# Rescheduling ScalarE's PSUM evacuations between the halving sums of the nucleus step

A Trainium2 kernel in raw Bass, reviewed for correctness before it was run.

## The reference

~~~python
import numpy as np
import jax
import jax.numpy as jnp
def _softmax(x, axis=-1):
    return jax.nn.softmax(x, axis=axis)
def _gelu(x):
    return jax.nn.gelu(x, approximate=True)
def _silu(x):
    return jax.nn.silu(x)
def _sigmoid(x):
    return jax.nn.sigmoid(x)
def _layernorm(x, axis=-1, eps=1e-05):
    m = jnp.mean(x, axis=axis, keepdims=True)
    v = jnp.var(x, axis=axis, keepdims=True)
    return (x - m) / jnp.sqrt(v + eps)
def _scatter_add(tgt, idx, src, axis=0):
    return tgt.at[idx].add(src)
def _segment_sum(src, seg, n):
    return jax.ops.segment_sum(src, seg, n)
kernel_name = 'mk_adj_preln_d4_adj_r2_b6d3b1'
def setup_inputs(seed: int=0):
    np.random.seed(seed)
    _w = jnp.asarray
    def _rec_inputs():
        import jax
        import jax.numpy as jnp
        _gk = jax.random.key(seed)
        x = -0.0002928 + 1 * jax.random.normal(jax.random.fold_in(_gk, 1), (2048, 512), jnp.float32)
        _a = jax.random.bernoulli(jax.random.fold_in(_gk, 2), 0.00390625, (2048, 2048))
        _a = jnp.logical_or(_a, jnp.swapaxes(_a, -1, -2))
        _a = jnp.logical_or(_a, jnp.eye(2048, dtype=bool))
        _af = _a.astype(jnp.float32)
        adj = _af
        return (x, adj)
    x, adj = _rec_inputs()
    def _L0_gnn_setup():
        import jax, jax.numpy as jnp
        import numpy as np
        N = 2048
        D_IN = 512
        H = 16
        DH = D_IN // H
        ALPHA = 0.2
        MASK_VAL = -65500.0
        key = jax.random.key(seed)
        ks = jax.random.split(key, 7)
        x = jax.random.normal(ks[0], (N, D_IN), dtype=jnp.float32)
        adj = jax.random.randint(ks[1], (N, N), 0, 2).astype(jnp.float32)
        s = 1.0 / np.sqrt(D_IN)
        W_seq = jax.random.normal(ks[2], (D_IN, D_IN), dtype=jnp.float32) * s
        a1 = jax.random.normal(ks[3], (DH,), dtype=jnp.float32) / np.sqrt(DH)
        a2 = jax.random.normal(ks[4], (DH,), dtype=jnp.float32) / np.sqrt(DH)
        W_out = jax.random.normal(ks[5], (D_IN, D_IN), dtype=jnp.float32) * s
        b_out = jax.random.normal(ks[6], (D_IN,), dtype=jnp.float32) * 0.01
        return {'x': x, 'adj': adj, 'W_seq': W_seq, 'a1': a1, 'a2': a2, 'W_out': W_out, 'b_out': b_out}
    _L0_gnn_all = _L0_gnn_setup()
    _L0_gnn_in = {k: v for k, v in _L0_gnn_all.items() if k in ('W_seq', 'a1', 'a2', 'W_out', 'b_out')}
    del _L0_gnn_all
    def _L1_gnn_setup():
        import jax, jax.numpy as jnp
        import numpy as np
        D_IN, D_ATTN, STEPS = (512, 64, 2)
        P_TOP, TAU, LN_EPS = (0.9, 1.0, 1e-05)
        N = 2048
        def _xavier(key, shape):
            fan_in, fan_out = (shape[0], shape[1])
            lim = jnp.sqrt(6.0 / (fan_in + fan_out))
            return jax.random.uniform(key, shape, jnp.float32, -lim, lim)
        def _adj_from_feats(Xa, W1, W2, W3):
            Q = Xa @ W1
            K = Xa @ W3
            logits = Q @ W2 @ K.T / TAU
            n = logits.shape[1]
            order = jnp.argsort(-logits, axis=1)
            vals = jnp.take_along_axis(logits, order, axis=1)
            probs = jax.nn.softmax(vals, axis=1)
            csum = jnp.cumsum(probs, axis=1)
            k_i = jnp.sum(csum < P_TOP, axis=1) + 1
            keep = jnp.arange(n)[None, :] < k_i[:, None]
            masked_sorted = jnp.where(keep, vals, -jnp.inf)
            rows = jnp.arange(n)[:, None]
            masked = jnp.full_like(logits, -jnp.inf).at[rows, order].set(masked_sorted)
            return jax.nn.softmax(masked, axis=1)
        key = jax.random.key(seed)
        ks = jax.random.split(key, 12)
        X = jax.random.normal(ks[0], (N, D_IN), jnp.float32)
        S = jax.random.uniform(ks[1], (N, N), jnp.float32)
        W1 = _xavier(ks[2], (D_IN, D_ATTN))
        W3 = _xavier(ks[3], (D_IN, D_ATTN))
        W2 = _xavier(ks[4], (D_ATTN, D_ATTN))
        U1_0 = _xavier(ks[5], (D_IN, D_IN))
        U1_1 = _xavier(ks[6], (D_IN, D_IN))
        U2_0 = _xavier(ks[7], (D_IN, D_IN))
        U2_1 = _xavier(ks[8], (D_IN, D_IN))
        gamma = jnp.ones((D_IN,), jnp.float32)
        beta = jnp.zeros((D_IN,), jnp.float32)
        return {'X': X, 'S': S, 'W1': W1, 'W2': W2, 'W3': W3, 'U1_0': U1_0, 'U1_1': U1_1, 'U2_0': U2_0, 'U2_1': U2_1, 'gamma': gamma, 'beta': beta}
    _L1_gnn_all = _L1_gnn_setup()
    _L1_gnn_in = {k: v for k, v in _L1_gnn_all.items() if k in ('W1', 'W2', 'W3', 'U1_0', 'U1_1', 'U2_0', 'U2_1', 'gamma', 'beta')}
    del _L1_gnn_all
    def _L2_gnn_setup():
        import jax, jax.numpy as jnp
        import numpy as np
        import math
        SENT_DIM = 512
        N_SENT = 2048
        key = jax.random.key(seed)
        ks = jax.random.split(key, 8)
        D = SENT_DIM
        s = 1.0 / math.sqrt(D)
        return {'sent_embed': jax.random.normal(ks[0], (N_SENT, D), dtype=jnp.float32), 'adj_tensor': jax.random.randint(ks[1], (N_SENT, N_SENT), 0, 2).astype(jnp.float32), 'W_q': jax.random.uniform(ks[2], (D, D), jnp.float32, -s, s), 'b_q': jax.random.uniform(ks[3], (D,), jnp.float32, -s, s), 'W_k': jax.random.uniform(ks[4], (D, D), jnp.float32, -s, s), 'b_k': jax.random.uniform(ks[5], (D,), jnp.float32, -s, s), 'W_v': jax.random.uniform(ks[6], (D, D), jnp.float32, -s, s), 'b_v': jax.random.uniform(ks[7], (D,), jnp.float32, -s, s)}
    _L2_gnn_all = _L2_gnn_setup()
    _L2_gnn_in = {k: v for k, v in _L2_gnn_all.items() if k in ('W_q', 'b_q', 'W_k', 'b_k', 'W_v', 'b_v')}
    del _L2_gnn_all
    def _L3_gnn_setup():
        import jax, jax.numpy as jnp
        import numpy as np
        ALPHA = 0.2
        NEG = -9000000000000000.0
        N, NFEAT, NHID, NHEADS = (2048, 512, 64, 8)
        EMB = NHID * NHEADS
        key = jax.random.key(seed)
        ks = jax.random.split(key, 16)
        x = jax.random.normal(ks[0], (N, NFEAT), dtype=jnp.float32)
        adj = (jax.random.uniform(ks[1], (N, N)) < 0.01).astype(jnp.float32)
        adj = jnp.maximum(adj, jnp.eye(N, dtype=jnp.float32))
        s = 0.05
        W = jax.random.normal(ks[2], (NHEADS, NFEAT, NHID), dtype=jnp.float32) * s
        a1 = jax.random.normal(ks[3], (NHEADS, NHID), dtype=jnp.float32) * s
        a2 = jax.random.normal(ks[4], (NHEADS, NHID), dtype=jnp.float32) * s
        W1 = jax.random.normal(ks[5], (EMB // 2, EMB), dtype=jnp.float32) * s
        b1 = jnp.zeros((EMB // 2,), dtype=jnp.float32)
        W2 = jax.random.normal(ks[6], (NFEAT // 4, EMB // 2), dtype=jnp.float32) * s
        b2 = jnp.zeros((NFEAT // 4,), dtype=jnp.float32)
        W3 = jax.random.normal(ks[7], (NFEAT // 2, NFEAT // 4), dtype=jnp.float32) * s
        b3 = jnp.zeros((NFEAT // 2,), dtype=jnp.float32)
        W4 = jax.random.normal(ks[8], (NFEAT, NFEAT // 2), dtype=jnp.float32) * s
        b4 = jnp.zeros((NFEAT,), dtype=jnp.float32)
        return {'x': x, 'adj': adj, 'W': W, 'a1': a1, 'a2': a2, 'W1': W1, 'b1': b1, 'W2': W2, 'b2': b2, 'W3': W3, 'b3': b3, 'W4': W4, 'b4': b4}
    _L3_gnn_all = _L3_gnn_setup()
    _L3_gnn_in = {k: v for k, v in _L3_gnn_all.items() if k in ('W', 'a1', 'a2', 'W1', 'b1', 'W2', 'b2', 'W3', 'b3', 'W4', 'b4')}
    del _L3_gnn_all
    return {'x': x, 'adj': adj, 'L0_gnn_W_seq': _L0_gnn_in['W_seq'], 'L0_gnn_a1': _L0_gnn_in['a1'], 'L0_gnn_a2': _L0_gnn_in['a2'], 'L0_gnn_W_out': _L0_gnn_in['W_out'], 'L0_gnn_b_out': _L0_gnn_in['b_out'], 'L1_gnn_W1': _L1_gnn_in['W1'], 'L1_gnn_W2': _L1_gnn_in['W2'], 'L1_gnn_W3': _L1_gnn_in['W3'], 'L1_gnn_U1_0': _L1_gnn_in['U1_0'], 'L1_gnn_U1_1': _L1_gnn_in['U1_1'], 'L1_gnn_U2_0': _L1_gnn_in['U2_0'], 'L1_gnn_U2_1': _L1_gnn_in['U2_1'], 'L1_gnn_gamma': _L1_gnn_in['gamma'], 'L1_gnn_beta': _L1_gnn_in['beta'], 'L2_gnn_W_q': _L2_gnn_in['W_q'], 'L2_gnn_b_q': _L2_gnn_in['b_q'], 'L2_gnn_W_k': _L2_gnn_in['W_k'], 'L2_gnn_b_k': _L2_gnn_in['b_k'], 'L2_gnn_W_v': _L2_gnn_in['W_v'], 'L2_gnn_b_v': _L2_gnn_in['b_v'], 'L3_gnn_W': _L3_gnn_in['W'], 'L3_gnn_a1': _L3_gnn_in['a1'], 'L3_gnn_a2': _L3_gnn_in['a2'], 'L3_gnn_W1': _L3_gnn_in['W1'], 'L3_gnn_b1': _L3_gnn_in['b1'], 'L3_gnn_W2': _L3_gnn_in['W2'], 'L3_gnn_b2': _L3_gnn_in['b2'], 'L3_gnn_W3': _L3_gnn_in['W3'], 'L3_gnn_b3': _L3_gnn_in['b3'], 'L3_gnn_W4': _L3_gnn_in['W4'], 'L3_gnn_b4': _L3_gnn_in['b4']}
def reference(x, adj, L0_gnn_W_seq, L0_gnn_a1, L0_gnn_a2, L0_gnn_W_out, L0_gnn_b_out, L1_gnn_W1, L1_gnn_W2, L1_gnn_W3, L1_gnn_U1_0, L1_gnn_U1_1, L1_gnn_U2_0, L1_gnn_U2_1, L1_gnn_gamma, L1_gnn_beta, L2_gnn_W_q, L2_gnn_b_q, L2_gnn_W_k, L2_gnn_b_k, L2_gnn_W_v, L2_gnn_b_v, L3_gnn_W, L3_gnn_a1, L3_gnn_a2, L3_gnn_W1, L3_gnn_b1, L3_gnn_W2, L3_gnn_b2, L3_gnn_W3, L3_gnn_b3, L3_gnn_W4, L3_gnn_b4):
    import jax
    import jax.numpy as jnp
    def _L0_gnn_ref(x, adj, W_seq, a1, a2, W_out, b_out):
        import jax, jax.numpy as jnp
        import numpy as np
        N = 2048
        D_IN = 512
        H = 16
        DH = D_IN // H
        ALPHA = 0.2
        MASK_VAL = -65500.0
        seq = (x @ W_seq).reshape(N, H, DH)
        score1 = jnp.einsum('nhd,d->hn', seq, a1)
        score2 = jnp.einsum('nhd,d->hn', seq, a2)
        scores = score1[:, :, None] + score2[:, None, :]
        scores = jax.nn.leaky_relu(scores, negative_slope=ALPHA)
        scores = scores + (1.0 - adj)[None, :, :] * MASK_VAL
        attn = jax.nn.softmax(scores, axis=-1)
        hidden = jnp.einsum('hij,jhd->ihd', attn, seq).reshape(N, D_IN)
        hidden = hidden @ W_out + b_out
        return jax.nn.elu(hidden)
    def _L1_gnn_ref(X, S, W1, W2, W3, U1_0, U1_1, U2_0, U2_1, gamma, beta):
        import jax, jax.numpy as jnp
        import numpy as np
        D_IN, D_ATTN, STEPS = (512, 64, 2)
        P_TOP, TAU, LN_EPS = (0.9, 1.0, 1e-05)
        N = 2048
        def _xavier(key, shape):
            fan_in, fan_out = (shape[0], shape[1])
            lim = jnp.sqrt(6.0 / (fan_in + fan_out))
            return jax.random.uniform(key, shape, jnp.float32, -lim, lim)
        def _adj_from_feats(Xa, W1, W2, W3):
            Q = Xa @ W1
            K = Xa @ W3
            logits = Q @ W2 @ K.T / TAU
            n = logits.shape[1]
            order = jnp.argsort(-logits, axis=1)
            vals = jnp.take_along_axis(logits, order, axis=1)
            probs = jax.nn.softmax(vals, axis=1)
            csum = jnp.cumsum(probs, axis=1)
            k_i = jnp.sum(csum < P_TOP, axis=1) + 1
            keep = jnp.arange(n)[None, :] < k_i[:, None]
            masked_sorted = jnp.where(keep, vals, -jnp.inf)
            rows = jnp.arange(n)[:, None]
            masked = jnp.full_like(logits, -jnp.inf).at[rows, order].set(masked_sorted)
            return jax.nn.softmax(masked, axis=1)
        n = X.shape[0]
        S = S + jnp.eye(n, dtype=X.dtype)
        R = S / jnp.clip(S.sum(axis=1, keepdims=True), 1e-12)
        Z = jnp.zeros_like(X)
        Xf, Xa = (X, X)
        U1s, U2s = ((U1_0, U1_1), (U2_0, U2_1))
        for s in range(STEPS):
            A = _adj_from_feats(Xa, W1, W2, W3)
            Xf = R @ Xf
            Xa = A @ Xa
            Z = Z + (Xf @ U1s[s] + Xa @ U2s[s])
        Y = X + Z
        mu = Y.mean(axis=-1, keepdims=True)
        var = Y.var(axis=-1, keepdims=True)
        return (Y - mu) * jax.lax.rsqrt(var + LN_EPS) * gamma + beta
    def _L2_gnn_ref(sent_embed, adj_tensor, W_q, b_q, W_k, b_k, W_v, b_v):
        import jax, jax.numpy as jnp
        import numpy as np
        import math
        SENT_DIM = 512
        N_SENT = 2048
        q = sent_embed @ W_q.T + b_q
        k = sent_embed @ W_k.T + b_k
        v = sent_embed @ W_v.T + b_v
        scale = 1.0 / math.sqrt(sent_embed.shape[-1])
        z = scale * (q @ k.T)
        spare_z = z * adj_tensor
        spare_z = jnp.where(spare_z == 0.0, jnp.asarray(-10000.0, spare_z.dtype), spare_z)
        attn = jax.nn.softmax(spare_z, axis=1)
        out = attn @ v
        return jax.nn.relu(out)
    def _L3_gnn_ref(x, adj, W, a1, a2, W1, b1, W2, b2, W3, b3, W4, b4):
        import jax, jax.numpy as jnp
        import numpy as np
        ALPHA = 0.2
        NEG = -9000000000000000.0
        N, NFEAT, NHID, NHEADS = (2048, 512, 64, 8)
        EMB = NHID * NHEADS
        Wh = jnp.einsum('nf,hfd->hnd', x, W)
        e_src = jnp.einsum('hnd,hd->hn', Wh, a1)
        e_dst = jnp.einsum('hnd,hd->hn', Wh, a2)
        e = jax.nn.leaky_relu(e_src[:, :, None] + e_dst[:, None, :], ALPHA)
        e = jnp.where(adj[None] > 0, e, NEG)
        att = jax.nn.softmax(e, axis=-1)
        h = jnp.einsum('hnm,hmd->hnd', att, Wh)
        h = jax.nn.elu(h)
        enc = jnp.transpose(h, (1, 0, 2)).reshape(x.shape[0], -1)
        out = jax.nn.relu(enc @ W1.T + b1)
        out = jax.nn.relu(out @ W2.T + b2)
        out = jax.nn.relu(out @ W3.T + b3)
        out = out @ W4.T + b4
        return out
    h = jnp.maximum(_layernorm(x, axis=-1), 0.0)
    x = x + _L0_gnn_ref(h, adj, L0_gnn_W_seq, L0_gnn_a1, L0_gnn_a2, L0_gnn_W_out, L0_gnn_b_out)
    h = jnp.maximum(_layernorm(x, axis=-1), 0.0)
    x = x + _L1_gnn_ref(h, adj, L1_gnn_W1, L1_gnn_W2, L1_gnn_W3, L1_gnn_U1_0, L1_gnn_U1_1, L1_gnn_U2_0, L1_gnn_U2_1, L1_gnn_gamma, L1_gnn_beta)
    h = jnp.maximum(_layernorm(x, axis=-1), 0.0)
    x = x + _L2_gnn_ref(h, adj, L2_gnn_W_q, L2_gnn_b_q, L2_gnn_W_k, L2_gnn_b_k, L2_gnn_W_v, L2_gnn_b_v)
    h = jnp.maximum(_layernorm(x, axis=-1), 0.0)
    x = x + _L3_gnn_ref(h, adj, L3_gnn_W, L3_gnn_a1, L3_gnn_a2, L3_gnn_W1, L3_gnn_b1, L3_gnn_W2, L3_gnn_b2, L3_gnn_W3, L3_gnn_b3, L3_gnn_W4, L3_gnn_b4)
    return x
_drawn_inputs = setup_inputs
def setup_inputs(seed=0):
    import zlib
    import numpy as np
    out = dict(_drawn_inputs(seed))
    spreads = {'L1_gnn_gamma': (1.0, 0.2),
     'L1_gnn_beta': (0.0, 0.1),
     'L3_gnn_b1': (0.0, 0.8),
     'L3_gnn_b2': (0.0, 0.674),
     'L3_gnn_b3': (0.0, 0.268),
     'L3_gnn_b4': (0.0, 0.1)}
    factors = {'L0_gnn_b_out': 3.574,
     'L2_gnn_W_q': 8.0,
     'L2_gnn_b_q': 31.228,
     'L2_gnn_W_k': 8.0,
     'L2_gnn_b_k': 64.0,
     'L2_gnn_b_v': 5.32,
     'L3_gnn_a1': 64.0,
     'L3_gnn_a2': 24.955}
    for name, (base, spread) in spreads.items():
        noise = np.random.default_rng([zlib.crc32(name.encode()), seed]).standard_normal(out[name].shape)
        drawn = base * np.exp(spread * noise) if base else spread * noise
        out[name] = jnp.asarray(drawn.astype(out[name].dtype))
    for name, factor in factors.items():
        out[name] = (out[name] * factor).astype(out[name].dtype)
    return out
~~~

## The kernel before

This version passed the check below.

Parts that the change does not touch are left out, as marked.

~~~python
import concourse.bass as bass
from concourse import mybir
import math
from contextlib import ExitStack, contextmanager
F32 = mybir.dt.float32
BF16 = mybir.dt.bfloat16
ALU = mybir.AluOpType
ACT = mybir.ActivationFunctionType
AX = mybir.AxisListType
RMAX = bass.bass_isa.ReduceOp.max
P = 128
N = 2048
D = 512
T = N // P
KD = D // P
BANK = 512
LN_EPS = 1e-5
TOP_EXPONENT = 76.0
SLOPE = 0.2
TOP_P = 0.9
DEPTH = 9.94
HALVINGS = 16
V_COLS = 1536
S_COLS = N - V_COLS
NOTHING = -10000.0
# ... lines 26 to 33 left out
class Core:
    WORDS = 53000
    def __init__(self, nc, ctx):
        self.nc, self.ctx = nc, ctx
        self.sb = ctx.enter_context(nc.sbuf_tensor("arena", [P, self.WORDS], F32))
        self.ps = ctx.enter_context(nc.psum_tensor("banks", [P, 8 * BANK], F32))
        self.at = 0
    def take(self, words, at=None):
        if at is not None:
            self.at = at
        a = self.at
# ... lines 45 to 49 left out
    def sem(self, name):
        self.sems.append(self.stack.enter_context(self.nc.semaphore(name)))
# ... lines 52 to 106 left out
def front(core, m, tag, x_dram, weights, loads=(), project=None, evac_dve=None, evac_act=None, banks=6,
          natural=None, prepare=None, pool_first=None, prepare_pe=None, act_own=False, dve_own=True):
    nc = core.nc
    sem = lambda n: core.sem(f"{tag}_{n}")
    X = core.take(T * D, m.ring).rearrange("p (t d) -> p t d", t=T)
# ... lines 112 to 119 left out
    TC = T // 4
    with nc.Block() as block:
# ... lines 122 to 130 left out
        def _(dve):
# ... lines 132 to 137 left out
            nc.vector.tensor_scalar_add(m.var[:, :], m.mv[:, :, 1], LN_EPS).then_inc(stats, 1)
            if prepare is not None:
                dve.wait_ge(w_in, 16 * len(weights))
                prepare(nc, dve, own)
# ... lines 142 to 146 left out
            dve.sem_inc(ht_ready, 2)
            if evac_dve is not None:
                dve.sem_inc(dve_out, 2)
            with dve.Fori(0, T // 2) as p:
                for u in range(2):
                    dve.wait_ge(t_done, p * 2 + (u + 1 + 2))
                    dve.wait_ge(mm_done, p * 2 + (u + 1))
                    nc.vector.tensor_copy(hT[:, u], core.bank(u).rearrange("p (k n) -> p k n", k=KD)) \
                        .then_inc(ht_ready, 1)
                if evac_dve is not None:
                    for u in range(2):
                        dve.wait_ge(mm_done, p * 2 + (u + 1 + 2))
                        evac_dve(nc, p * 2 + u, u).then_inc(dve_out, 1)
        @block.scalar
        def _(act):
            act.wait_ge(stats, 1)
            nc.scalar.activation(m.std[:, :], m.var[:, :], ACT.Sqrt).then_inc(root, 1)
            act.wait_ge(norm, 1)
            if evac_act is not None:
                act.sem_inc(act_out, 2)
            def normalise(t, u, ahead):
                act.wait_ge(t_done, ahead + 1)
                if natural is not None:
                    act.wait_ge(nat_out, ahead + 1)
                nc.scalar.activation(hs[:, u], tile(X, t), ACT.Relu, bias=cols(m.nmr, t, 1),
                                     scale=cols(m.rstd, t, 1)).then_inc(h_ready, 1)
            with act.Fori(0, T // 2) as p:
                for u in range(2):
                    normalise(p * 2 + u, u, p * 2 + u)
                if evac_act is not None:
                    for u in range(2):
                        act.wait_ge(mm_done, p * 2 + (u + 1 + 2))
                        evac_act(nc, p * 2 + u, u).then_inc(act_out, 1)
        @block.tensor
        def _(pe):
            pe.wait_ge(w_in, 16 * len(weights))
            if prepare is not None:
                pe.wait_ge(prep, 1)
            pe.sem_inc(t_done, 2)
            pe.sem_inc(mm_done, 2)
            with pe.Fori(0, T // 2) as p:
# ... lines 188 to 194 left out
                for u in range(2):
                    pe.wait_ge(ht_ready, p * 2 + (u + 1 + 2))
                    if evac_dve is not None:
                        pe.wait_ge(dve_out, p * 2 + (u + 1))
                    if evac_act is not None:
                        pe.wait_ge(act_out, p * 2 + (u + 1))
                    project(nc, hT[:, u], u).then_inc(mm_done, 1)
        @block.gpsimd
        def _(pool):
            if pool_first is not None:
                pool_first(nc, pool)
            if natural is not None:
                pool.sem_inc(nat_out, 2)
                with pool.Fori(0, T // 2) as p:
# ... lines 209 to 216 left out
def graph_attention(core, m, tag, heads, x_dram, adjT, w_dram, a1_dram, a2_dram, c_dram, degree):
    nc = core.nc
    H, DH = heads, D // heads
    m.adj_loads += 1
    W = core.take(KD * D, m.w).rearrange("p (k d) -> p k d", k=KD)
# ... lines 222 to 224 left out
    V = core.take(T * D, m.big_c).rearrange("p (t d) -> p t d", t=T)
# ... lines 226 to 228 left out
    S = core.take(T * 2 * H, m.free).rearrange("p (t h) -> p t h", t=T)
    G, FF = (core.take(T * H).rearrange("p (t h) -> p t h", t=T) for _ in range(2))
# ... lines 231 to 294 left out
    Q = 32
    IB = N // BANK
# ... lines 297 to 308 left out
    def heads_in_pairs(eng, head):
        head(0, 0, False)
        with eng.Fori(0, H // 2 - 1) as p:
            head(p * 2 + 1, 1, True)
            head(p * 2 + 2, 0, True)
        head(H - 1, 1, True)
    with nc.Block() as block:
        @block.sync
# ... lines 317 to 395 left out
        def _(pe):
# ... lines 397 to 405 left out
            def head(h, par, before):
                def products(jt, v):
                    pe.wait_ge(prob_done, h * T + (jt + 3))
                    pe.wait_ge(v_ready, h * T + (jt + 1))
                    for b in range(nb):
                        for i in range(IB):
                            last = nc.tensor.matmul(sums(par, b)[i * Q:(i + 1) * Q, :], Vs[:, v, b * Q:(b + 1) * Q],
                                                    Pt[:, v, i * BANK:(i + 1) * BANK], start=False, stop=False,
                                                    skip_group_check=True)
                    last.then_inc(mm_done, 1)
                pe.wait_ge(fin_done, h + 1)
                for b in range(nb):
                    nc.tensor.matmul(sums(par, b), m.zeros[:, 0:P], m.zeros[:, :], start=True, stop=False,
                                     skip_group_check=True)
                for jt in range(4):
                    products(jt, jt % 2)
# ... lines 422 to 434 left out
def mix_out(core, m, tag, hid, x_dram, w_dram, b_dram, y_dram):
    nc = core.nc
    sem = lambda n: core.sem(f"{tag}_{n}")
    X = core.take(T * D, m.ring).rearrange("p (t d) -> p t d", t=T)
    hs = core.take(2 * D).rearrange("p (u d) -> p u d", u=2)
    hT = core.take(2 * D).rearrange("p (u k n) -> p u k n", u=2, k=KD)
    W = core.take(KD * D, m.w).rearrange("p (k d) -> p k d", k=KD)
# ... lines 442 to 446 left out
    biased = sem("biased")
    with nc.Block() as block:
        @block.sync
        def _(sp):
            sp.dma_start(X[:, :, :], x_dram.rearrange("t p d -> p t d")).then_inc(loaded, 16)
            sp.dma_start(W[:, :, :], w_dram).then_inc(loaded, 16)
            sp.dma_start(b[:, :], b_dram).then_inc(loaded, 16)
            sp.sem_inc(stored, 32)
            with sp.Fori(0, T) as t:
                sp.wait_ge(o_ready, t + 1)
                sp.dma_start(rows(y_dram, t), tile(X, t)).then_inc(stored, 16)
            sp.wait_ge(stored, 16 * T + 32)
        @block.scalar
        def _(act):
            with act.Fori(0, T // 2) as p:
                for u in range(2):
                    act.wait_ge(t_done, p * 2 + (u + 1))
                    nc.scalar.activation(hs[:, u], tile(hid, p * 2 + u), ACT.Copy).then_inc(h_ready, 1)
                for u in range(2):
                    act.wait_ge(lo_ready, p * 2 + (u + 1))
                    nc.scalar.activation(ex[:, u], lo[:, u], ACT.Exp).then_inc(ex_ready, 1)
        @block.tensor
        def _(pe):
            pe.wait_ge(loaded, 48)
            pe.sem_inc(t_done, 2)
            pe.sem_inc(mm_done, 2)
            with pe.Fori(0, T // 2) as p:
                for u in range(2):
                    pe.wait_ge(h_ready, p * 2 + (u + 1))
                    pe.wait_ge(ht_ready, p * 2 + (u + 1))
                    for k in range(KD):
                        last = nc.tensor.transpose(core.bank(u)[:, k * P:(k + 1) * P],
                                                   hs[:, u, k * P:(k + 1) * P], m.ident[:, :])
                    last.then_inc(t_done, 1)
                for u in range(2):
                    pe.wait_ge(ht_ready, p * 2 + (u + 3))
                    pe.wait_ge(biased, p * 2 + (u + 1))
                    accumulate(nc, core.bank(2 + u), [(hT[:, u, k], W[:, k]) for k in range(KD)]).then_inc(mm_done, 1)
        @block.vector
        def _(dve):
            dve.sem_inc(ht_ready, 2)
            dve.sem_inc(biased, 2)
            dve.wait_ge(loaded, 48)
            with dve.Fori(0, T // 2) as p:
                for u in range(2):
                    dve.wait_ge(t_done, p * 2 + (u + 3))
                    dve.wait_ge(mm_done, p * 2 + (u + 1))
                    nc.vector.tensor_copy(hT[:, u], core.bank(u).rearrange("p (k n) -> p k n", k=KD)) \
                        .then_inc(ht_ready, 1)
                for u in range(2):
                    dve.wait_ge(mm_done, p * 2 + (u + 3))
                    nc.vector.tensor_tensor(yb[:, u], core.bank(2 + u), b[:, :], ALU.add).then_inc(biased, 1)
                    dve.wait_ge(biased, p * 2 + (u + 3))
                    nc.vector.tensor_scalar_min(lo[:, u], yb[:, u], 0.0).then_inc(lo_ready, 1)
                for u in range(2):
                    link = Chain(dve, vec, p * 2 + u)
                    dve.wait_ge(ex_ready, p * 2 + (u + 1))
                    link(nc.vector.scalar_tensor_tensor(o[:, u], yb[:, u], 0.0, ex[:, u], ALU.max, ALU.add))
                    nc.vector.scalar_tensor_tensor(tile(X, p * 2 + u), o[:, u], -1.0, tile(X, p * 2 + u),
                                                   ALU.add, ALU.add).then_inc(o_ready, 1)
def nucleus_front(core, m, x_dram, w1t_dram, w2_dram, w3_dram, h_dram):
    nc = core.nc
    A = W2N
    W3 = core.take(KD * A, m.w).rearrange("p (k a) -> p k a", k=KD)
    W12 = core.take(KD * A).rearrange("p (k a) -> p k a", k=KD)
    W1T, W2 = core.take(D), core.take(A)
    XA = core.take(T * D, m.big_b).rearrange("p (t d) -> p t d", t=T)
    KQ = core.take(2 * N, T * D).rearrange("p (s n) -> p s n", s=2)
    folded, stored = core.sem("nf_folded"), core.sem("nf_stored")
    def project(nc, hT, u):
        accumulate(nc, core.bank(2 + u)[0:A, 0:P], [(W3[:, k], hT[:, k]) for k in range(KD)])
        return accumulate(nc, core.bank(2 + u)[0:A, P:2 * P], [(W12[:, k], hT[:, k]) for k in range(KD)])
    def evac_dve(nc, t, u):
        return nc.vector.tensor_copy(KQ[0:A, :, bass.ds(t * P, P)],
                                     core.bank(2 + u)[0:A, 0:2 * P].rearrange("p (s n) -> p s n", s=2))
    fold_in = core.sem("nf_fold_loaded")
    with nc.Block() as block:
        @block.sync
        def _(sp):
            sp.dma_start(W1T[0:A, :], w1t_dram).then_inc(fold_in, 16)
            sp.dma_start(W2[0:A, :], w2_dram).then_inc(fold_in, 16)
        @block.tensor
        def _(pe):
            pe.wait_ge(fold_in, 32)
            for k in range(KD):
                last = nc.tensor.matmul(core.bank(6)[:, k * A:(k + 1) * A], W1T[0:A, k * P:(k + 1) * P], W2[0:A, :],
                                        start=True, stop=True)
            last.then_inc(folded, 1)
        @block.vector
        def _(dve):
            dve.wait_ge(folded, 1)
            nc.vector.tensor_copy(W12[:, :, :], core.bank(6)[:, 0:KD * A].rearrange("p (k a) -> p k a", k=KD))
    front(core, m, "nf", x_dram, [(W3[:, :, :], w3_dram)], project=project, evac_dve=evac_dve, natural=XA)
    with nc.Block() as block:
        @block.sync
        def _(sp):
            sp.dma_start(h_dram.rearrange("t p d -> p t d"), XA[:, :, :]).then_inc(stored, 16)
            sp.wait_ge(stored, 16)
    return XA, KQ, W3, W12
def tiles_ahead(eng, before, at):
    before(0, 0)
    with eng.Fori(0, T // 2 - 1) as p:
        before(p * 2 + 1, 1)
        at(p * 2, 0)
        before(p * 2 + 2, 0)
        at(p * 2 + 1, 1)
    before(T - 1, 1)
    at(T - 2, 0)
    at(T - 1, 1)
def nucleus_step(core, m, tag, XA, XF, KQ, adjT, xa_out, xf_out):
    nc = core.nc
    sem = lambda n: core.sem(f"{tag}_{n}")
    E = core.take(2 * N, m.ring).rearrange("p (u n) -> p u n", u=2)
    b = core.take(2 * N).rearrange("p (u n) -> p u n", u=2)
    A = core.take(N)
    AT = core.take(N).rearrange("p (t n) -> p t n", t=T)
    C = core.take(N + 4, m.big_c)
    adj = core.take(N).rearrange("p (t n) -> p t n", t=T)
    xas, xfs = core.take(D), core.take(D)
    ramp = core.take(S_COLS).bitcast(BF16).rearrange("p (u n) -> p u n", u=2)
    sign = core.take(S_COLS).bitcast(BF16).rearrange("p (u n) -> p u n", u=2)
    qs = core.take(P, m.free)
    small = core.take(32)
    mx, nmax, Z1, Z2, rest, goal, mid, got, r, s, q, above, rS = (small[:, 2 * n:2 * n + 2] for n in range(13))
    aim, low, high, all_, left, S = (small[:, n:n + 1] for n in range(26, 32))
    q_ready, l_done, max_done, nmax_ready, e_ready = (sem(n) for n in ("q", "logits", "max", "minus_max", "exp"))
    adj_in, r_done, a_ready, t_done, t_moved = (sem(n) for n in ("adj", "r_product", "nucleus", "turned", "turned_moved"))
    m_done, s_done, xa_ready, xa_stored, rs_ready = (sem(n) for n in ("a_product", "searched", "xa", "xa_stored", "a_sum"))
    xf_moved, xf_chain, xf_ready, xf_stored, vec = (sem(n) for n in ("xf_moved", "xf_sum", "xf", "xf_stored", "v_chain"))
    mid_ready, got_ready, acc_ready, ends_ready, gp = (sem(n) for n in (
        "mid", "v_sum", "s_sums", "interval", "g_chain"))
    G = 4
    NG = T // G
    lbank, rbank, mbank = core.bank(0, 4), core.bank(7), core.bank(6)
    HALF = HALVINGS // 2
    TURNS = {True: (1, 3, 11, 13), False: (0, 1, 6, 7)}
    ratio = lambda h: math.exp(DEPTH / 2 ** (h + 2))
    SLACK = 4e-6
    first_mid = lambda i: i * (2 * HALF + 1) + HALF + 2
    first_sum = lambda i: i * (2 * HALF) + HALF
    def rounds(eng, body):
        for i in range(2):
            body(i, i)
        with eng.Fori(0, (T - 4) // 2) as p:
            body(p * 2 + 2, 0)
            body(p * 2 + 3, 1)
        for i in range(T - 2, T):
            body(i, i % 2)
    fixed = lambda i, n: type(i) is int and i == n
    beyond = lambda i, n: type(i) is int and i >= n
    def halvings(i, u):
        for h in range(HALF):
            if fixed(i, T - 1):
                yield u, HALF + h, h
            else:
                yield u, HALF + h, 2 * h
                yield 1 - u, h, 2 * h + 1
    def halving_mid(i, n):
        return first_mid(i) + (n if fixed(i, T - 1) else n - 1)
    with nc.Block() as block:
        @block.sync
        def _(sp):
            def load(i, u):
                sp.wait_ge(r_done, i + 1)
                sp.dma_start(adj[:, :, :], adjT[:, :, bass.ds(i * P, P)].rearrange("t p n -> p t n")) \
                    .then_inc(adj_in, 16)
            def store(i, u):
                sp.wait_ge(xf_ready, i + 1)
                sp.dma_start(rows(xf_out, i), xfs[:, :]).then_inc(xf_stored, 16)
                sp.wait_ge(xa_ready, i + 2)
                sp.dma_start(rows(xa_out, i), xas[:, :]).then_inc(xa_stored, 16)
            sp.sem_inc(xf_stored, 16)
            sp.sem_inc(xa_stored, 16)
            tiles_ahead(sp, load, store)
            sp.wait_ge(xf_stored, 16 * (T + 1))
            sp.wait_ge(xa_stored, 16 * (T + 1))
        @block.tensor
        def _(pe):
            def logits(i):
                pe.wait_ge(q_ready, i + 1)
                if not fixed(i, 0):
                    pe.wait_ge(e_ready, i * 2)
                for c in range(N // BANK):
                    last = nc.tensor.matmul(core.bank(c), qs[0:W2N, :], KQ[0:W2N, 0, c * BANK:(c + 1) * BANK],
                                            start=True, stop=True)
                last.then_inc(l_done, 1)
            def r_product(i):
                pe.wait_ge(adj_in, i * 16 + 16)
                pe.wait_ge(xf_moved, i + 1)
                accumulate(nc, rbank, [(adj[:, jt], XF[:, jt]) for jt in range(T)]).then_inc(r_done, 1)
            def turn(i, groups):
                pe.wait_ge(a_ready, i + 1)
                for g in groups:
                    pe.wait_ge(t_moved, i * NG + (g + 1))
                    for c in range(G):
                        last = nc.tensor.transpose(core.bank(4 + g % 2)[:, c * P:(c + 1) * P],
                                                   A[:, (g * G + c) * P:(g * G + c + 1) * P], m.ident[:, :])
                    last.then_inc(t_done, 1)
            def a_product(i):
                pe.wait_ge(t_moved, i * NG + (NG + 2))
                pe.wait_ge(xa_ready, i + 1)
                accumulate(nc, mbank, [(AT[:, jt], XA[:, jt]) for jt in range(T)]).then_inc(m_done, 1)
            def body(i, u):
                if not beyond(i, T - 2):
                    logits(i + 2)
                if not fixed(i, 0):
                    turn(i - 1, range(NG // 2))
                r_product(i)
                if not fixed(i, 0):
                    turn(i - 1, range(NG // 2, NG))
                    a_product(i - 1)
            pe.sem_inc(l_done, 1)
            pe.sem_inc(r_done, 1)
            pe.sem_inc(m_done, 1)
            pe.sem_inc(t_done, 1)
            logits(0)
            logits(1)
            rounds(pe, body)
            turn(T - 1, range(NG))
            a_product(T - 1)
        @block.scalar
        def _(act):
            def query(i):
                act.wait_ge(l_done, i + 1)
                nc.scalar.activation(qs[0:W2N, :], KQ[0:W2N, 1, bass.ds(i * P, P)], ACT.Copy).then_inc(q_ready, 1)
            def exps(i, u):
                act.wait_ge(s_done, i + 1)
                act.wait_ge(nmax_ready, i + 1)
                for part, Z in ((slice(0, V_COLS), Z1), (slice(V_COLS, N), Z2)):
                    nc.scalar.activation(E[:, u, part], lbank[:, part], ACT.Exp, bias=nmax[:, u:u + 1],
                                         accum_out=Z[:, u:u + 1]).then_inc(e_ready, 1)
            def sums(u, mids):
                act.wait_ge(mid_ready, mids)
                for func, out, total in ((ACT.Relu, ramp, r), (ACT.Sign, sign, s)):
                    nc.scalar.activation(out[:, u, :], E[:, u, V_COLS:N], func, bias=mid[:, u:u + 1], scale=-1.0,
                                         accum_out=total[:, u:u + 1]).then_inc(acc_ready, 1)
            def move_xf(i):
                act.wait_ge(r_done, i + 2)
                act.wait_ge(xf_stored, i * 16 + 16)
                nc.scalar.activation(xfs[:, :], rbank, ACT.Copy).then_inc(xf_moved, 1)
            def move_turned(i, g):
                act.wait_ge(m_done, i + 1)
                act.wait_ge(t_done, i * NG + (g + 2))
                nc.scalar.activation(AT[:, g * G:(g + 1) * G, :],
                                     core.bank(4 + g % 2).rearrange("p (c n) -> p c n", c=G), ACT.Copy) \
                    .then_inc(t_moved, 1)
            def move_xa(i, u):
                act.wait_ge(m_done, i + 2)
                act.wait_ge(rs_ready, i + 1)
                act.wait_ge(xa_stored, i * 16 + 16)
                nc.scalar.activation(xas[:, :], mbank, ACT.Copy, scale=rS[:, u:u + 1]).then_inc(xa_ready, 1)
            def body(i, u):
                if not beyond(i, T - 2):
                    query(i + 2)
                many = not fixed(i, T - 1)
                for slot, h, n in halvings(i, u):
                    sums(slot, halving_mid(i, n))
                    if not fixed(i, 0) and n in TURNS[many]:
                        move_turned(i - 1, TURNS[many].index(n))
                    if n == 5 and not fixed(i, 0) and not fixed(i, 1):
                        move_xa(i - 2, u)
                if not beyond(i, T - 2):
                    exps(i + 2, u)
                move_xf(i)
            act.sem_inc(t_moved, 2)
            act.sem_inc(xf_moved, 1)
            act.sem_inc(xa_ready, 1)
            query(0)
            query(1)
            exps(0, 0)
            for h in range(HALF):
                sums(0, h + 1)
            exps(1, 1)
            rounds(act, body)
            move_xa(T - 2, T % 2)
            for g in range(NG):
                move_turned(T - 1, g)
            move_xa(T - 1, (T - 1) % 2)
        @block.gpsimd
        def _(pool):
            def start(i, u):
                c = slice(u, u + 1)
                pool.wait_ge(e_ready, i * 2 + 2)
                nc.gpsimd.tensor_tensor(goal[:, c], Z1[:, c], Z2[:, c], ALU.add).then_inc(gp, 1)
                pool.wait_ge(gp, 1)
                nc.gpsimd.tensor_scalar(mid[:, c], goal[:, c], 0.0, math.exp(-DEPTH / 2), ALU.mult, ALU.add) \
                    .then_inc(gp, 1)
                pool.wait_ge(gp, 2)
                nc.gpsimd.tensor_scalar(goal[:, c], goal[:, c], TOP_P, None, ALU.mult).then_inc(gp, 1)
                pool.wait_ge(gp, 3)
                nc.gpsimd.tensor_tensor(rest[:, c], goal[:, c], Z2[:, c], ALU.subtract).then_inc(mid_ready, 1)
                pool.sem_clear(gp)
            def move_mid(u, h, sums):
                c = slice(u, u + 1)
                up, down = ratio(h), 1 / ratio(h)
                pool.wait_ge(acc_ready, sums * 2)
                pool.wait_ge(got_ready, sums)
                nc.gpsimd.tensor_tensor(above[:, c], r[:, c], got[:, c], ALU.add).then_inc(gp, 1)
                nc.gpsimd.tensor_scalar(q[:, c], s[:, c], float(S_COLS), mid[:, c], ALU.add, ALU.mult).then_inc(gp, 1)
                pool.wait_ge(gp, 2)
                nc.gpsimd.tensor_scalar(q[:, c], q[:, c], -0.5, above[:, c], ALU.mult, ALU.add).then_inc(gp, 1)
                pool.wait_ge(gp, 3)
                nc.gpsimd.tensor_scalar(q[:, c], q[:, c], rest[:, c], up - down, ALU.is_ge, ALU.mult).then_inc(gp, 1)
                pool.wait_ge(gp, 4)
                nc.gpsimd.tensor_scalar(mid[:, c], q[:, c], down, mid[:, c], ALU.add, ALU.mult).then_inc(mid_ready, 1)
                pool.sem_clear(gp)
            def round_(i, u):
                for slot, h, n in halvings(i, u):
                    move_mid(slot, h, first_sum(i) + (n + 1))
                if not fixed(i, 0):
                    xf_sum(i - 1)
                if not beyond(i, T - 2):
                    pool.wait_ge(ends_ready, i * 2 + 2)
                    start(i + 2, u)
                elif fixed(i, T - 2):
                    pool.sem_inc(mid_ready, 1)
            def xf_sum(i):
                pool.wait_ge(xf_moved, i + 2)
                nc.gpsimd.tensor_tensor(xfs[:, :], xfs[:, :], tile(XF, i), ALU.add).then_inc(xf_chain, 1)
                pool.wait_ge(xf_chain, i + 1)
                nc.gpsimd.tensor_tensor(xfs[:, :], xfs[:, :], cols(m.rdeg, i, 1).broadcast_to([P, D]), ALU.mult) \
                    .then_inc(xf_ready, 1)
            start(0, 0)
            for h in range(HALF):
                move_mid(0, h, h + 1)
            start(1, 1)
            rounds(pool, round_)
            xf_sum(T - 1)
        @block.vector
        def _(dve):
            PER = 8
            def rowmax(i, u):
                dve.wait_ge(l_done, i + 2)
                nc.vector.tensor_reduce(mx[:, u:u + 1], lbank, AX.X, ALU.max).then_inc(max_done, 1)
                dve.wait_ge(max_done, i + 1)
                nc.vector.tensor_scalar(nmax[:, u:u + 1], mx[:, u:u + 1], -1.0, None, ALU.mult).then_inc(nmax_ready, 1)
            def summed(u, mids):
                dve.wait_ge(mid_ready, mids)
                nc.vector.scalar_tensor_tensor(b[:, u, 0:V_COLS], E[:, u, 0:V_COLS], mid[:, u:u + 1],
                                               E[:, u, 0:V_COLS], ALU.is_gt, ALU.mult, accum_out=got[:, u:u + 1]) \
                    .then_inc(got_ready, 1)
            def nucleus(i, u, mids):
                link = Chain(dve, vec, i * PER)
                end, c = ratio(HALVINGS - 1), slice(u, u + 1)
                dve.wait_ge(mid_ready, mids)
                nc.vector.tensor_scalar(high, mid[:, c], end * (1 + SLACK), None, ALU.mult).then_inc(ends_ready, 1)
                nc.vector.tensor_copy(aim, goal[:, c]).then_inc(ends_ready, 1)
                link(nc.vector.tensor_scalar(low, mid[:, c], (1 - SLACK) / end, None, ALU.mult))
                dve.wait_ge(t_done, i * NG + 1)
                link(nc.vector.scalar_tensor_tensor(A[:, :], E[:, u, :], low, E[:, u, :], ALU.is_gt, ALU.mult,
                                                    accum_out=all_))
                dve.sem_inc(s_done, 1)
                dve.wait_ge(ends_ready, i * 2 + 2)
                link(nc.vector.scalar_tensor_tensor(b[:, u, :], A[:, :], high, A[:, :], ALU.is_le, ALU.mult,
                                                    accum_out=left))
                link(nc.vector.tensor_tensor(C[:, 0:1], all_, left, ALU.subtract))
                link(nc.vector.tensor_tensor_scan(C[:, 1:N + 1], b[:, u, :], b[:, u, :], C[:, 0:1], ALU.add, ALU.max))
                link(nc.vector.scalar_tensor_tensor(b[:, u, :], C[:, 0:N], aim, b[:, u, :], ALU.is_ge, ALU.mult))
                link(nc.vector.scalar_tensor_tensor(A[:, :], b[:, u, :], -1.0, A[:, :], ALU.mult, ALU.add, accum_out=S))
                dve.sem_inc(a_ready, 1)
                if not fixed(i, 0):
                    dve.wait_ge(xa_ready, i)
                link(nc.vector.reciprocal(rS[:, c], S))
                dve.sem_inc(rs_ready, 1)
                assert link.k == PER, link.k
            def body(i, u):
                for slot, h, n in halvings(i, u):
                    summed(slot, halving_mid(i, n))
                    if n == 7 and not beyond(i, T - 2):
                        rowmax(i + 2, u)
                nucleus(i, u, first_mid(i) + (HALF if fixed(i, T - 1) else 2 * HALF - 1))
            dve.sem_inc(s_done, 2)
            rowmax(0, 0)
            rowmax(1, 1)
            for h in range(HALF):
                summed(0, h + 1)
            rounds(dve, body)
def nucleus_sum(core, m, tag, xa_dram, xf_dram, y_dram, u1_dram, u2_dram, W3, W12, y_out):
    nc = core.nc
    sem = lambda n: core.sem(f"{tag}_{n}")
    again = y_out is not None
    XA = core.take(T * D, m.big_b).rearrange("p (t d) -> p t d", t=T)
    XF = core.take(T * D, 0).rearrange("p (t d) -> p t d", t=T)
    KQ = core.take(2 * N).rearrange("p (s n) -> p s n", s=2)
    Y = core.take(T * D, m.ring).rearrange("p (t d) -> p t d", t=T)
    hs = core.take(4 * D).rearrange("p (u d) -> p u d", u=4)
    U = core.take(2 * KD * D, m.big_c).rearrange("p (s k d) -> p s k d", s=2, k=KD)
    hT = core.take(4 * D).rearrange("p (u k n) -> p u k n", u=4, k=KD)
    loaded, y_in = sem("loaded"), sem("y_loaded")
    h_ready, t_done, ht_ready, mm_done, y_ready, stored = (sem(n) for n in ("h", "turned", "hT", "products", "y", "stored"))
    with nc.Block() as block:
        @block.sync
        def _(sp):
            for dst, src in ((U[:, 0], u1_dram), (U[:, 1], u2_dram), (XF[:, :, :], xf_dram.rearrange("t p d -> p t d")),
                             (XA[:, :, :], xa_dram.rearrange("t p d -> p t d"))):
                sp.dma_start(dst, src).then_inc(loaded, 16)
            sp.dma_start(Y[:, :, :], y_dram.rearrange("t p d -> p t d")).then_inc(y_in, 16)
            if again:
                with sp.Fori(0, T) as t:
                    sp.wait_ge(y_ready, t + 3)
                    sp.dma_start(rows(y_out, t), tile(Y, t)).then_inc(stored, 16)
                sp.wait_ge(stored, 16 * T)
        @block.scalar
        def _(act):
            act.wait_ge(loaded, 64)
            with act.Fori(0, T // 2) as p:
                for u in range(2):
                    act.wait_ge(t_done, p * 2 + (u + 1))
                    nc.scalar.activation(hs[:, 2 * u], tile(XF, p * 2 + u), ACT.Copy)
                    nc.scalar.activation(hs[:, 2 * u + 1], tile(XA, p * 2 + u), ACT.Copy).then_inc(h_ready, 1)
# ... lines 857 to 899 left out
def nucleus_out(core, m, Y, x_dram, gamma_dram, beta_dram, out_dram):
    nc = core.nc
    sem = lambda n: core.sem(f"no_{n}")
    X = core.take(T * D, m.big_b).rearrange("p (t d) -> p t d", t=T)
# ... lines 904 to 944 left out
def dot_attention(core, m, x_dram, adj_dram, weights, biases, x_out):
    nc = core.nc
    sem = lambda n: core.sem(f"dot_{n}")
    W = [core.take(KD * D, n * KD * D).rearrange("p (k d) -> p k d", k=KD) for n in range(3)]
    kT = core.take(T * D, T * D).rearrange("p (k n) -> p k n", k=KD)
    qT = core.take(T * D, m.big_b).rearrange("p (k n) -> p k n", k=KD)
    V = core.take(T * D, m.big_c).rearrange("p (t d) -> p t d", t=T)
# ... lines 952 to 967 left out
    AT = core.take(N).rearrange("p (t n) -> p t n", t=T)
# ... lines 969 to 973 left out
    G, NG = 4, T // 4
    SCALE = 1.0 / float(D) ** 0.5
# ... lines 976 to 980 left out
    with nc.Block() as block:
# ... lines 982 to 1023 left out
        def _(act):
# ... lines 1025 to 1027 left out
            def exps(i, u):
                if not (type(i) is int and i == T - 1):
                    query(i + 1)
                act.wait_ge(max_ready, i + 1)
# ... lines 1032 to 1051 left out
        def _(dve):
            PER = 4
            def mask(i, u):
                link = Chain(dve, vec, i * PER)
                dve.wait_ge(l_done, i + 2)
                dve.wait_ge(e_ready, i) if not (type(i) is int and i == 0) else None
                dve.wait_ge(adj_in[u], (i - u) * 8 + 16)
                nc.vector.scalar_tensor_tensor(s[:, :], lbank, SCALE, adj[:, u], ALU.mult, ALU.mult).then_inc(l_read, 1)
# ... lines 1060 to 1087 left out
def mlp_out(core, m, hid, x_dram, w, b, out_dram):
    nc = core.nc
    sem = lambda n: core.sem(f"mlp_{n}")
    X = core.take(T * D, m.ring).rearrange("p (t d) -> p t d", t=T)
# ... lines 1092 to 1204 left out
def graph_layers_kernel(nc, io):
    with ExitStack() as ctx:
        core = Core(nc, ctx)
        m = layout(core)
        m.adj_loaded, m.adj_loads = ctx.enter_context(nc.semaphore("adjacency_loaded")), 0
        dram = lambda name, shape=(T, P, D): nc.dram_tensor(name, list(shape), F32, kind="Internal").ap()
# ... lines 1211 to 1215 left out
        with core.layer():
            setup(core, m)
            hid = graph_attention(core, m, "gat0", 16, tiles(io["x"]), adjT, chunks(io["L0_W"]),
                                  io["L0_a1"], io["L0_a2"], dram("c0", (16, N)), True)
            mix_out(core, m, "mix0", hid, tiles(io["x"]), chunks(io["L0_W_out"]), io["L0_b_out"], x1)
        with core.layer():
            XA, KQ, W3, W12 = nucleus_front(core, m, x1, io["L1_W1T"], io["L1_W2"], chunks(io["L1_W3"]), y0)
            nucleus_step(core, m, "n0", XA, XA, KQ, adjT, xa1, xf1)
            XA, XF, KQ, _ = nucleus_sum(core, m, "s0", xa1, xf1, y0, chunks(io["L1_U1_0"]), chunks(io["L1_U2_0"]),
                                        W3, W12, y1)
            nucleus_step(core, m, "n1", XA, XF, KQ, adjT, xa2, xf2)
            _, _, _, Y = nucleus_sum(core, m, "s1", xa2, xf2, y1, chunks(io["L1_U1_1"]), chunks(io["L1_U2_1"]),
# ... lines 1228 to 1231 left out
        with core.layer():
            hid = graph_attention(core, m, "gat3", 8, x3, adjT, chunks(io["L3_W"]), io["L3_a1"], io["L3_a2"],
                                  dram("c3", (8, N)), False)
            mlp_out(core, m, hid, x3, [chunks(io[f"L3_W{n}T"]) for n in range(1, 5)],
                    [io[f"L3_b{n}"] for n in range(1, 5)], tiles(io["out"]))
def kernel(**inputs):
# ... lines 1238 to 1243 left out
    arrays = {
        "x": a["x"], "adj": a["adj"], "adjT": a["adj"].T,
        "L0_W": a["L0_gnn_W_seq"], "L0_a1": wide(np.tile(a["L0_gnn_a1"], 16)), "L0_a2": wide(np.tile(a["L0_gnn_a2"], 16)),
# ... lines 1247 to 1256 left out
    }
    nc = bacc.Bacc("TRN2", target_bir_lowering=False, num_devices=1)
    io = {}
    for name, v in arrays.items():
        arrays[name] = v = np.ascontiguousarray(v)
        io[name] = nc.dram_tensor(name, v.shape, mybir.dt.from_np(v.dtype), kind="ExternalInput").ap()
    io["out"] = nc.dram_tensor("out", (N, D), F32, kind="ExternalOutput").ap()
# ... lines 1264 to 1267 left out
~~~

## The change

The change moves ScalarE's PSUM evacuations within `nucleus_step`. `move_xf` leaves the end of a tile's round and runs as `move_xf(i - 1)` after the second sum of the next round, so ScalarE does not stand waiting for `r_product(i)` at the end of a round. The `TURNS` slots for the transposed groups are shifted to fit around it, in the ordinary rounds and in the shorter last one. A final `move_xf(T - 1)` after the rounds completes the count.

~~~diff
--- before.py
+++ after.py
@@ -578,9 +578,9 @@
     G = 4
     NG = T // G
     lbank, rbank, mbank = core.bank(0, 4), core.bank(7), core.bank(6)
     HALF = HALVINGS // 2
-    TURNS = {True: (1, 3, 11, 13), False: (0, 1, 6, 7)}
+    TURNS = {True: (2, 3, 10, 11), False: (0, 2, 5, 6)}
     ratio = lambda h: math.exp(DEPTH / 2 ** (h + 2))
     SLACK = 4e-6
     first_mid = lambda i: i * (2 * HALF + 1) + HALF + 2
     first_sum = lambda i: i * (2 * HALF) + HALF
@@ -702,13 +702,14 @@
                 for slot, h, n in halvings(i, u):
                     sums(slot, halving_mid(i, n))
                     if not fixed(i, 0) and n in TURNS[many]:
                         move_turned(i - 1, TURNS[many].index(n))
+                    if n == 1 and not fixed(i, 0):
+                        move_xf(i - 1)
                     if n == 5 and not fixed(i, 0) and not fixed(i, 1):
                         move_xa(i - 2, u)
                 if not beyond(i, T - 2):
                     exps(i + 2, u)
-                move_xf(i)
             act.sem_inc(t_moved, 2)
             act.sem_inc(xf_moved, 1)
             act.sem_inc(xa_ready, 1)
             query(0)
@@ -717,8 +718,9 @@
             for h in range(HALF):
                 sums(0, h + 1)
             exps(1, 1)
             rounds(act, body)
+            move_xf(T - 1)
             move_xa(T - 2, T % 2)
             for g in range(NG):
                 move_turned(T - 1, g)
             move_xa(T - 1, (T - 1) % 2)
~~~

## The check

The check is the build for the chip, then a run in the instruction-level simulator with its race detector on. The run must end, and the outputs must be finite and agree with the reference within bounds. The ways it can end:

A. it passes
B. a data race: two accesses to the same memory (SBUF, PSUM or DRAM) that nothing orders, a PSUM bank conflict among them
C. a semaphore race: a wait that different increments can meet, or an increment or clear that is not ordered with a wait and can change what the wait sees
D. deadlock or hang: instructions wait on each other for ever, whether the build finds the cycle, the simulator stops, or the run times out
E. NaN or inf turns up in an output or on the way
F. wrong values: finite, but they differ from the reference by more than the check allows
G. a read of memory that was never written or still holds another tile's data, or an access out of bounds
H. the build refuses the kernel: no space, an operand or instruction that the hardware rules do not allow, or a check of the builder such as low-precision accumulation
I. the chip stops the program with an error

## The review, before the run

Semaphores alone order the engines here, and each engine runs its own list in program order. The Trainium skill's PSUM page calls ScalarE's queue strict FIFO. The main risk of moving ScalarE work is therefore a wait placed ahead of the work that would satisfy it.

**`xfs` and bank 7.** `r_product(i)` waits `xf_moved >= i + 1`. With the initial increment, that is `move_xf(i-1)`, now at n=1 of ScalarE's body(i). `move_xf(i-1)` itself waits for `r_product(i-1)`, which is in PE's body(i-1), and for the store of `xfs` for tile i-2. That store needs `xf_sum(i-2)`, which Pool runs after the `halvings` of round i-1. There is no cycle and no unordered access. The total of `xf_moved` is 1 + 16 as before, because `move_xf(T - 1)` follows the rounds.

**Pool.** `xf_sum(i-1)` comes after the `halvings` of round i and waits `xf_moved >= i + 1`, which n=1 of the same round supplies. Safe.

**Banks 4 and 5, `AT`.** `turn` waits `t_moved` and `move_turned` waits `m_done` and `t_done`. The counts do not change, only the positions. Groups 0 and 1 of `turn(i-1)` come before `r_product(i)` on PE, and groups 2 and 3 come after it.

**Logits, `E`, `mid`, searches.** These waits are untouched. `exps` still comes after the sums in rounds 0 to 13.

**Adjacency load.** SP runs `load(i)` after `store(i-2)`. That store contains `sp.wait_ge(xa_ready, i + 2)` with its own index, so it needs `move_xa(i-2)`. ScalarE runs `move_xa(i-2)` at n=5 of body(i). So `r_product(i)` cannot start before ScalarE passes n=5 of body(i), and groups 2 and 3 of `turn(i-1)` cannot either. `move_turned(i-1, 2)` must therefore come after `move_xa(i-2)` in ScalarE's program.

**Ordinary rounds.** The slots are (2, 3, 10, 11). Groups 2 and 3 move at n=10 and 11, after n=5. Safe. In body(1) there is no `move_xa`, and `load(1)` is issued before any store. Safe.

**Last round, i=15.** `halvings` yields n = 0..7, and the slots are now (0, 2, 5, 6). Group 2 is at n=5. In the body the `n in TURNS[many]` test precedes `if n == 5 ...: move_xa(i - 2, u)`. So ScalarE issues `move_turned(14, 2)` first and `move_xa(13)` second. With numbers:

- ScalarE, in `move_turned(14, 2)`, waits `t_done >= 14*4 + 4 = 60`. The initial 1, 56 increments from tiles 0 to 13, and groups 0 and 1 of tile 14 make 59. The 60th is `turn(14)` group 2.
- PE reaches that group only after `r_product(15)`, which waits `adj_in >= 256`. Sixteen loads of 16 make 256, so it needs `load(15)`.
- SP runs `load(15)` after the `tiles_ahead` loop, whose last call is `store(13)`. That call waits `xa_ready >= 15`: the initial 1 plus `move_xa(0)` to `move_xa(13)`. Only 14 have arrived.
- `move_xa(13)` is the next ScalarE action after the blocked one.

This closes a ring: ScalarE waits on PE, PE on SP, SP on ScalarE. Pool and DVE then starve, since sums 6 and 7 never run. Nothing else increments `t_done`, `adj_in` or `xa_ready`. The old slots (0, 1, 6, 7) put group 2 at n=6, after `move_xa(13)`, which is why the earlier version ended.

No earlier failure shows up. Tiles 0 to 14 have consistent waits, no operand or dtype changes, no new memory is read, and the arithmetic is the same. The first `nucleus_step` ("n0") stops in its last round.

The least trusted place is `False: (0, 2, 5, 6)` together with the order of the three `if` statements in ScalarE's `body`.

A 2%, B 1%, C 1%, D 94%, E 0.5%, F 0.5%, G 0.5%, H 0.5%, I 0%.

Forecast: D

## The result

The version deadlocked.

~~~text
DeadlockException: Deadlock detected!
simulate(): machine quiescent with 10 timeline(s) still parked — deadlock:
  core 0 I-2589: parked on SemWait { wait: SyncWait { sync_type: semaphore, id: 181, ant_name: Some("n0_xa"), wait_mode: sem_ge_reg, wait_value: None, wait_reg: Some("SP_tmp_2574") }, receive_overhead_ns: 0 }
  core 0 I-2964: parked on SemWait { wait: SyncWait { sync_type: semaphore, id: 174, ant_name: Some("n0_adj"), wait_mode: sem_ge_imm, wait_value: Some(256), wait_reg: None }, receive_overhead_ns: 12 }
  core 0 I-3592: parked on SemWait { wait: SyncWait { sync_type: semaphore, id: 177, ant_name: Some("n0_turned"), wait_mode: sem_ge_imm, wait_value: Some(60), wait_reg: None }, receive_overhead_ns: 8 }
  core 0 I-3595: parked on DeviceAcquire { device: Engine { engine: Activation, component: WAIT_STAGE }, role: OTHER, parts: DeviceParts { mask: 65535, mode: 0 } }
  core 0 I-4936: parked on SemWait { wait: SyncWait { sync_type: semaphore, id: 191, ant_name: Some("n0_s_sums"), wait_mode: sem_ge_imm, wait_value: Some(510), wait_reg: None }, receive_overhead_ns: 8 }
  core 0 I-5450: parked on SemWait { wait: SyncWait { sync_type: semaphore, id: 189, ant_name: Some("n0_mid"), wait_mode: sem_ge_imm, wait_value: Some(272), wait_reg: None }, receive_overhead_ns: 7 }
  core 0 I-5452: parked on DeviceAcquire { device: Engine { engine: DVE, component: WAIT_STAGE }, role: OTHER, parts: DeviceParts { mask: 65535, mode: 0 } }
  core 0 I-5453: parked on DeviceAcquire { device: Engine { engine: DVE, component: WAIT_STAGE }, role: OTHER, parts: DeviceParts { mask: 65535, mode: 0 } }
  core 0 I-5454: parked on DeviceAcquire { device: Engine { engine: DVE, component: WAIT_STAGE }, role: OTHER, parts: DeviceParts { mask: 65535, mode: 0 } }
  core 0 I-5456: parked on DeviceAcquire { device: Engine { engine: DVE, component: WAIT_STAGE }, role: OTHER, parts: DeviceParts { mask: 65535, mode: 0 } }
  Core 0: ACT waits for PE, PE waits for SP, SP waits for ACT.
  The program has branches, so an instruction said to be still to come may never run.
  Core 0: ACT is stuck at I-3592 (Activation, kernel.py:690): n0_turned (Sem177) is 59 and must be >= 60. PE I-2986 (Matmult, kernel.py:642) would add 1, but comes 21 instructions after I-2964, where PE is stuck; 5 more instructions would add to it.
  Core 0: PE is stuck at I-2964 (EventSemaphore, just before kernel.py:215): n0_adj (Sem174) is 240 and must be >= 256. SP I-2565 (DMACopy, kernel.py:611) adds 16 on each pass of its loop, and SP is stuck in that loop at I-2589; 2 more instructions would add to it.
[cut]
~~~

## The repair

A later version passed the same check. Against the failing version:

~~~diff
--- before.py
+++ after.py
@@ -600,30 +600,42 @@
                 yield u, HALF + h, h
             else:
                 yield u, HALF + h, 2 * h
                 yield 1 - u, h, 2 * h + 1
     def halving_mid(i, n):
         return first_mid(i) + (n if fixed(i, T - 1) else n - 1)
     with nc.Block() as block:
         @block.sync
         def _(sp):
-            def load(i, u):
+            def load(i):
                 sp.wait_ge(r_done, i + 1)
                 sp.dma_start(adj[:, :, :], adjT[:, :, bass.ds(i * P, P)].rearrange("t p n -> p t n")) \
                     .then_inc(adj_in, 16)
-            def store(i, u):
+            def store_xf(i):
                 sp.wait_ge(xf_ready, i + 1)
                 sp.dma_start(rows(xf_out, i), xfs[:, :]).then_inc(xf_stored, 16)
+            def store_xa(i):
                 sp.wait_ge(xa_ready, i + 2)
                 sp.dma_start(rows(xa_out, i), xas[:, :]).then_inc(xa_stored, 16)
+            def body(i, u):
+                if not fixed(i, 0) and not fixed(i, 1):
+                    store_xa(i - 2)
+                if not fixed(i, T - 1):
+                    load(i + 1)
+                if not fixed(i, 0):
+                    store_xf(i - 1)
             sp.sem_inc(xf_stored, 16)
             sp.sem_inc(xa_stored, 16)
-            tiles_ahead(sp, load, store)
+            load(0)
+            rounds(sp, body)
+            store_xf(T - 1)
+            store_xa(T - 2)
+            store_xa(T - 1)
             sp.wait_ge(xf_stored, 16 * (T + 1))
             sp.wait_ge(xa_stored, 16 * (T + 1))
         @block.tensor
         def _(pe):
             def logits(i):
                 pe.wait_ge(q_ready, i + 1)
                 if not fixed(i, 0):
                     pe.wait_ge(e_ready, i * 2)
                 for c in range(N // BANK):
~~~

## Why

**Where the two sides stand in the code**

In ScalarE's `body`, the test `if not fixed(i, 0) and n in TURNS[many]` stands before `if n == 5 and not fixed(i, 0) and not fixed(i, 1): move_xa(i - 2, u)`.
In the last round, i = 15, `halvings` yields n = 0 to 7 and the slots are `False: (0, 2, 5, 6)`.
At n = 5 ScalarE therefore issues `move_turned(14, 2)` and only then `move_xa(13)`.

PE's `body(15)` runs `turn(14, range(2))`, then `r_product(15)`, then groups 2 and 3 of `turn(14)`.

SP runs `tiles_ahead(sp, load, store)`. The last trip of its loop, p = 6, is `load(13)`, `store(12)`, `load(14)`, `store(13)`. `load(15)` follows the loop.

**The ring**

- ScalarE waits `t_done >= 14*4 + (2 + 2) = 60`. The count is 1 + 14·4 + 2 = 59, which is the tool's "n0_turned (Sem177) is 59 and must be >= 60". The total is 65, so six increments remain. The tool names I-2986 and "5 more instructions", which makes I-2986 the end of group 2 of `turn(14)`.
- PE is held before that group by `r_product(15)`, which waits `adj_in >= 256`. The tool prints 240. Fifteen loads, 0 to 14, have landed and `load(15)` has not.
- SP is still in its loop, parked on `n0_xa`. With `load(14)` done, the only `xa_ready` wait left in the loop is that of `store(13)`: `sp.wait_ge(xa_ready, i + 2)`, which is 15. By the code the count is 1 + 13 = 14.
- The fifteenth increment is `move_xa(13)`, the next step on ScalarE behind its blocked wait.

The tool says the same: "ACT waits for PE, PE waits for SP, SP waits for ACT."
Pool and DVE are victims. Pool's 510 is (15·16 + 8 + 7)·2, the wait for sum n = 6 of round 15. DVE's 272 is 15·17 + 10 + 7, its `summed` at n = 7.

The entry that closes the ring is the third one of the short tuple, 6 before and 5 now. At 6, `move_xa(13)` had already been issued. The entries for ordinary rounds, (2, 3, 10, 11), keep groups 2 and 3 after n = 5, and the run got through those rounds. The move of `move_xf` is not part of the ring: `move_xf(14)` at n = 1 was passed.

**The repair**

It leaves `TURNS` and ScalarE alone and cuts the SP edge.
`store` is split into `store_xf` and `store_xa`. SP's new `body(i)` runs `store_xa(i - 2)`, then `load(i + 1)`, then `store_xf(i - 1)`.
`load(15)` now falls in `body(14)`, behind `store_xa(12)`. That needs `move_xa(12)`, which ScalarE runs in its own round 14. `store_xa(13)` moves to `body(15)`, after `load(15)`.
PE can then run `r_product(15)` and group 2, ScalarE's 60 is met, and `move_xa(13)` follows.

In general `load(i)` used to depend on `move_xa(i - 2)` in ScalarE's same round. It now depends on `move_xa(i - 3)`, one round earlier. This is a cure: a dependency that the data never needed is gone, and no wait value was changed.

The three stores added after `rounds(sp, body)` complete the sixteen of each kind. Dropping the unused `u` from `load` has no bearing on the fault.

A smaller change should also break this ring: the short tuple with its last two entries at 6 and 7, or the `move_xa` test placed above the `move_turned` test. Not run. Both would keep the tight coupling of `load(i)` to `move_xa(i - 2)`.

**Not settled**

The tool's output is cut, so the value of `n0_xa` comes from the code. What I-3595 is cannot be told from the text shown.

## On a chip

It would hang on a chip as well: the ring is made of program order and semaphore counts, so no timing can open it. The Trainium skill, "Debugging Trainium Hangs", lists an unsatisfiable set of semaphore waits among the usual causes of a hang. That rests on the code and that page; no run on a chip is shown.

## The review in hindsight

The review was right, in letter and in mechanism. The deciding step was to leave the changed ScalarE code and read SP's order: "SP runs `load(i)` after `store(i-2)`", where that store waits for `move_xa(i-2)`. From it came a rule for the new slots, that groups 2 and 3 must be moved after `move_xa(i-2)`. Applied to both tuples, the rule cleared the long one and failed the short one, where n = 5 is shared and the order of the `if` statements decides.

Its figures, 60 against 59 for `t_done` and 256 for `adj_in`, are those the tool printed. Its remark that sums 6 and 7 never run fits Pool's wait for 510.

One phrase is loose. "Tiles 0 to 14 have consistent waits" should speak of rounds, since part of the work that blocks in round 15 belongs to tiles 13 and 14.

## What to carry to other kernels

When a wait is moved earlier on an in-order engine, list what that engine issues after it and ask whether any other engine needs one of those items before it can meet the wait. Follow the chain through the DMA queue too: a load placed behind a store inherits the store's wait, even where the data do not need it.
Check first and last rounds with their own numbers, because a shorter schedule can put two steps into one slot, where the order of the statements decides.
If a load need not follow a store, consider issuing it before the store's wait; keep the load's own wait, and check that what meets it does not itself depend on that store.
